# Rework of edge-key preparation: out-of-window test by summed strays, with work spread from VectorE to ScalarE and GpSimd

A Trainium2 kernel in raw Bass, reviewed for correctness before it was run.

## The reference

~~~python
import numpy as np
import jax
import jax.numpy as jnp
def _softmax(x, axis=-1):
    return jax.nn.softmax(x, axis=axis)
def _gelu(x):
    return jax.nn.gelu(x, approximate=True)
def _silu(x):
    return jax.nn.silu(x)
def _sigmoid(x):
    return jax.nn.sigmoid(x)
def _layernorm(x, axis=-1, eps=1e-05):
    m = jnp.mean(x, axis=axis, keepdims=True)
    v = jnp.var(x, axis=axis, keepdims=True)
    return (x - m) / jnp.sqrt(v + eps)
def _scatter_add(tgt, idx, src, axis=0):
    return tgt.at[idx].add(src)
def _segment_sum(src, seg, n):
    return jax.ops.segment_sum(src, seg, n)
kernel_name = 'mk_gnn_preln_d2_gnn_r8_67fe4c'
def setup_inputs(seed: int=0):
    np.random.seed(seed)
    _w = jnp.asarray
    def _rec_inputs():
        import jax
        import jax.numpy as jnp
        _gk = jax.random.key(seed)
        x = -0.0002928 + 1 * jax.random.normal(jax.random.fold_in(_gk, 1), (1024, 512), jnp.float32)
        _s = jax.random.randint(jax.random.fold_in(_gk, 2), (16384,), 0, 1024, jnp.int32)
        _d = jax.random.randint(jax.random.fold_in(_gk, 3), (16384,), 0, 1024, jnp.int32)
        _loop = jnp.arange(1024, dtype=jnp.int32)
        src = jnp.concatenate([_s, _d, _loop])
        dst = jnp.concatenate([_d, _s, _loop])
        _o = jnp.argsort(dst, stable=True)
        src = src[_o]
        dst = dst[_o]
        return (x, src, dst)
    x, src, dst = _rec_inputs()
    def _L0_gnn_setup():
        import jax, jax.numpy as jnp
        import numpy as np
        NEG = -1000000.0
        key = jax.random.key(seed)
        ks = jax.random.split(key, 8)
        N, D_IN, D_Q, D_K, E = (1024, 512, 512, 512, 32768)
        s = 1.0 / np.sqrt(D_IN)
        return {'x': jax.random.normal(ks[0], (N, D_IN), dtype=jnp.float32), 'edge_index': jax.random.randint(ks[1], (2, E), 0, N, dtype=jnp.int64), 'Wq': jax.random.normal(ks[2], (D_IN, D_Q), dtype=jnp.float32) * s, 'bq': jax.random.normal(ks[3], (D_Q,), dtype=jnp.float32) * 0.01, 'Wk': jax.random.normal(ks[4], (D_IN, D_K), dtype=jnp.float32) * s, 'bk': jax.random.normal(ks[5], (D_K,), dtype=jnp.float32) * 0.01, 'Wv': jax.random.normal(ks[6], (D_IN, D_K), dtype=jnp.float32) * s, 'bv': jax.random.normal(ks[7], (D_K,), dtype=jnp.float32) * 0.01}
    _L0_gnn_all = _L0_gnn_setup()
    _L0_gnn_in = {k: v for k, v in _L0_gnn_all.items() if k in ('Wq', 'bq', 'Wk', 'bk', 'Wv', 'bv')}
    del _L0_gnn_all
    def _L1_gnn_setup():
        import jax, jax.numpy as jnp
        import numpy as np
        N = 6250
        DIM = 512
        E = 18750
        key = jax.random.key(seed)
        k_x, k_src, k_dst, k_w, k_b = jax.random.split(key, 5)
        x = jax.random.normal(k_x, (N, DIM), dtype=jnp.float32)
        src = jax.random.randint(k_src, (E,), 0, N)
        dst = jax.random.randint(k_dst, (E,), 0, N)
        edge_index = jnp.stack([src, dst], axis=0)
        bound = 1.0 / np.sqrt(DIM)
        W = jax.random.uniform(k_w, (DIM, DIM), minval=-bound, maxval=bound, dtype=jnp.float32)
        b = jax.random.uniform(k_b, (DIM,), minval=-bound, maxval=bound, dtype=jnp.float32)
        alpha = jnp.float32(0.5)
        return {'x': x, 'edge_index': edge_index, 'num_nodes': N, 'alpha': alpha, 'W': W, 'b': b}
    _L1_gnn_all = _L1_gnn_setup()
    _L1_gnn_in = {k: v for k, v in _L1_gnn_all.items() if k in ('alpha', 'W', 'b')}
    del _L1_gnn_all
    return {'x': x, 'src': src, 'dst': dst, 'L0_gnn_Wq': _L0_gnn_in['Wq'], 'L0_gnn_bq': _L0_gnn_in['bq'], 'L0_gnn_Wk': _L0_gnn_in['Wk'], 'L0_gnn_bk': _L0_gnn_in['bk'], 'L0_gnn_Wv': _L0_gnn_in['Wv'], 'L0_gnn_bv': _L0_gnn_in['bv'], 'L1_gnn_alpha': _L1_gnn_in['alpha'], 'L1_gnn_W': _L1_gnn_in['W'], 'L1_gnn_b': _L1_gnn_in['b']}
def reference(x, src, dst, L0_gnn_Wq, L0_gnn_bq, L0_gnn_Wk, L0_gnn_bk, L0_gnn_Wv, L0_gnn_bv, L1_gnn_alpha, L1_gnn_W, L1_gnn_b):
    import jax
    import jax.numpy as jnp
    def _L0_gnn_ref(x, edge_index, Wq, bq, Wk, bk, Wv, bv):
        import jax, jax.numpy as jnp
        import numpy as np
        NEG = -1000000.0
        q = x @ Wq + bq
        k = x @ Wk + bk
        v = x @ Wv + bv
        N = x.shape[0]
        adj = jnp.zeros((N, N), dtype=x.dtype).at[edge_index[0], edge_index[1]].set(1.0)
        a = q @ k.T / jnp.sqrt(jnp.asarray(q.shape[-1], dtype=x.dtype))
        a = a * adj + (1.0 - adj) * NEG
        attn = jax.nn.softmax(a, axis=-1)
        return attn @ v
    def _L1_gnn_ref(x, edge_index, num_nodes, alpha, W, b):
        import jax, jax.numpy as jnp
        import numpy as np
        N = 6250
        DIM = 512
        E = 18750
        src = edge_index[0]
        dst = edge_index[1]
        agg = jax.ops.segment_sum(x[src], dst, num_segments=num_nodes)
        deg = jax.ops.segment_sum(jnp.ones_like(dst, dtype=x.dtype), dst, num_segments=num_nodes)
        deg = jnp.maximum(deg, 1.0)
        agg = agg / deg[:, None]
        return x + alpha * (agg @ W.T + b)
    edge_index = jnp.stack([src, dst])
    h = jnp.maximum(_layernorm(x, axis=-1), 0.0)
    x = x + _L0_gnn_ref(h, edge_index, L0_gnn_Wq, L0_gnn_bq, L0_gnn_Wk, L0_gnn_bk, L0_gnn_Wv, L0_gnn_bv)
    h = jnp.maximum(_layernorm(x, axis=-1), 0.0)
    x = x + _L1_gnn_ref(h, edge_index, 1024, L1_gnn_alpha, L1_gnn_W, L1_gnn_b)
    return x
_drawn_inputs = setup_inputs
def setup_inputs(seed=0):
    import zlib
    import numpy as np
    out = dict(_drawn_inputs(seed))
    spreads = {}
    factors = {'L0_gnn_bq': 64.0, 'L0_gnn_bk': 64.0, 'L0_gnn_bv': 6.21, 'L1_gnn_b': 7.539}
    for name, (base, spread) in spreads.items():
        noise = np.random.default_rng([zlib.crc32(name.encode()), seed]).standard_normal(out[name].shape)
        drawn = base * np.exp(spread * noise) if base else spread * noise
        out[name] = jnp.asarray(drawn.astype(out[name].dtype))
    for name, factor in factors.items():
        out[name] = (out[name] * factor).astype(out[name].dtype)
    return out
~~~

## The kernel before

This version passed the check below.

Parts that the change does not touch are left out, as marked.

~~~python
import concourse.bass as bass
from concourse import mybir
from contextlib import ExitStack
from itertools import groupby
import math
F32 = mybir.dt.float32
F32R = mybir.dt.float32r
BF16 = mybir.dt.bfloat16
I32 = mybir.dt.int32
I8 = mybir.dt.int8
ALU = mybir.AluOpType
ACT = mybir.ActivationFunctionType
AX = mybir.AxisListType
P = 128
N, D, E = 1024, 512, 33792
NT = N // P
KD = D // P
ET = E // P
HALF = N // 2
NEG = -1.0e6
EPS = 1e-5
SCALE = 1.0 / float(D) ** 0.5
GRP = 64
NG = N // GRP
TPB = 33
EXACT = 4096
BATCH = 8
NB = ET // BATCH
RING = 3
STEP = 4
SLACK, DRIFT = 2.0, 6.0
# ... lines 32 to 34 left out
WIN = max(width(t) for t in range(ET))
LAG = [i for i in range(1, TPB) if P * i // TPB - P * (i - 1) // TPB < STEP]
# ... lines 37 to 43 left out
FIRST = {g: min(t for t in range(ET) if any(p[0] == g for p in pieces(t))) for g in range(NG)}
LAST = {g: max(t for t in range(ET) if any(p[0] == g for p in pieces(t))) for g in range(NG)}
PE_ORDER = ("Mk0 Mk1 c1 bb c2 M0 c2 T0 c1 M1 T1 c1 T2 c1 M2 c1 M3 c1 T3 c2 G0 T4 G1 G2 g c2 T5 c1 G3 T6 T7 u c3 G4 G5 G6 c3 "
           "V0 c3 V1 V2 V3 c2 G7 V4 c2 V5 c2 V6 V7 c3")
ACT_ORDER = ("sum0 sum1 sq0 sum2 sum3 k0 sq1 sq2 rows0 k1 sum4 T0 rows1 sq3 rows2 sum5 T1 T2 k2 sum6 sq4 M0 M1 rows3 M2 M3 "
           "k3 T3 k4 wv0 rows4 sq5 sum7 sq6 T4 rows5 sq7 k5 G0 T5 rows6 k6 G1 rows7 T6 T7 G2 G3 u G4 k7 wv1 k8 G5 G6 k9 V0 "
           "k10 V1 V2 k11 V3 G7 k12 k13 V4 V5 V6 k14 V7 k15")
DVE_ORDER = ("o4 bb o4 T0 o3 T1 T2 M0 o1 M1 M2 M3 T3 gsum o1 usum o2 T4 g wv0 o2 G0 T5 o1 T6 G1 T7 G2 o2 dot0 dot1 G3 dot2 "
           "wv1 u o2 G4 o2 dot3 G5 dot4 G6 V0 o1 V1 o3 dot5 o1 V2 dot6 V3 G7 o2 V4 dot7 o2 V5 V6 V7")
WARM = 8
# ... lines 54 to 65 left out
PE_STEPS, ACT_STEPS, DVE_STEPS = steps(PE_ORDER), steps(ACT_ORDER), steps(DVE_ORDER)
PROJ = [s for s in PE_STEPS if s[0] in ("M", "u", "G", "V")]
NPROJ = len(PROJ)
def gnn_kernel(nc, x_d, src_d, dst_d, wqT_d, wkT_d, wv_d, wT_d, bq_d, bk_d, bv_d, b_d, alpha_d, out_d):
    with ExitStack() as ctx:
        ctx.enter_context(nc.sbuf_tensor("arena", [P, 53150], F32))
# ... lines 72 to 79 left out
        def place(name, shape, dt, offset):
            return nc.alloc_sbuf_tensor_at(name, shape, dt, offset=offset)
        def small(name, shape, dt):
            size = 2 if dt == BF16 else 4
            for s in shape[1:]:
                size *= s
            return place(name, shape, dt, region(size))
        KB = 1024
# ... lines 88 to 91 left out
        GT = [place("GT_hi", [P, NT, KD, P], F32R, r_G), place("GT_lo", [P, NT, KD, P], F32R, r_G + 16 * KB)]
# ... lines 93 to 98 left out
        V = [place("V_hi", [P, NT, D], F32R, r_V), place("V_lo", [P, NT, D], F32R, r_V + 16 * KB)]
        h1 = place("h1", [P, NT, D], F32, r_V)
        o_sb = place("o_sb", [P, NT, D], F32, r_V)
        A = place("A", [P, NT, N], F32R, r_A)
        A_f = A[:, :, :].bitcast(F32)
        A_i = A[:, :, :].bitcast(I32)
        R = place("R", [P, NT, N], I8, r_R)
        u_sb = place("u_sb", [P, D], F32, r_R)
        uh = [place(f"uh{i}", [P, D], F32, r_R + (2 + 4 * i) * KB) for i in range(2)]
        xs = place("xs", [P, NT, D], F32, r_x)
        wv = [place("wv_hi", [P, KD, D], F32R, r_W0), place("wv_lo", [P, KD, D], F32R, r_W0 + 8 * KB)]
        wv_raw = place("wv_raw", [P, KD, D], F32, r_W0 + 8 * KB)
        KEY = 1280
        iota_i = place("iota_i", [P, NT * WIN], I32, r_W2)
        win_i = place("win_i", [P, ET], I32, r_W2 + KEY)
        win0 = place("win0", [P, ET], F32, r_W2 + 2 * KEY)
        key_t = [place(f"key_t{i}", [P, ET], F32, r_W2 + (3 + i) * KEY) for i in range(4)]
        wide = place("wide", [P, ET], F32, r_W2 + 9 * KEY)
        win_f = place("win_f", [P, ET // TPB, TPB], F32, r_W2 + 10 * KEY)
        top_f = place("top_f", [P, ET], F32, r_W2 + 11 * KEY)
        key_i = [place(f"key_i{i}", [P, ET], I32, r_W2 + (7 + i) * KEY) for i in range(2)]
        M = [place("M_hi", [P, KD, D], F32R, r_W2), place("M_lo", [P, KD, D], F32R, r_W2 + 8 * KB)]
        pr = [place(f"pr{i}", [P, N], F32, r_W0 + 4 * KB * i) for i in range(2)]
        pT = [[place(f"pT_hi{i}", [P, NT, P], F32R, r_W0 + (8 + 8 * i) * KB),
               place(f"pT_lo{i}", [P, NT, P], F32R, r_W0 + (12 + 8 * i) * KB)] for i in range(2)]
        h2f = [place(f"h2f{i}", [P, D], F32, r_W0 + (24 + 2 * i) * KB) for i in range(2)]
        r_st = [place(f"r_st{i}", [P, HALF], F32R, r_W0 + (24 + 2 * i) * KB) for i in range(2)]
        b_sb = place("b_sb", [P, D], F32, r_W0 + 28 * KB)
        bv_sb = place("bv_sb", [P, D], F32, r_W0 + 30 * KB)
        ohL = place("ohL", [P, RING, BATCH, P], BF16, r_W1)
# ... lines 129 to 140 left out
        wt_raw = place("wt_raw", [P, KD, D], F32, r_W1 + 8 * KB)
        r_e = region(4 * ET * 4)
        src_i, dst_i = (place(n, [P, ET], I32, r_e + 4 * ET * i) for i, n in enumerate(("src_i", "dst_i")))
        lo_b, key_b = (place(n, [P, ET, 2], BF16, r_e + 4 * ET * (2 + i)) for i, n in enumerate(("lo_b", "key_b")))
        dsum = place("dsum", [P, N], F32R, r_e)
        iotaW = small("iotaW", [P, NT * WIN], BF16)
        ident, ones_r = small("ident", [P, P], F32), small("ones_r", [P, P], F32R)
        bqk = small("bqk", [P, 2, KD], F32)
        bqk_s = small("bqk_s", [P, 2, KD], F32)
        bprod, g0 = small("bprod", [P, KD + 1], F32), small("g0", [P, KD], F32)
        bb, c_f, negc = small("bb", [P, 1], F32), small("c_f", [P, NT], F32), small("negc", [P, NT], F32)
        bn = small("bn", [P, NT, 6], F32)
        mv = small("mv", [P, NT, 2], F32)
        xsum, xsq, nmean = (small(n, [P, NT], F32) for n in ("xsum", "xsq", "nmean"))
        nhalf = small("nhalf", [P, 1], F32)
        diag_d = small("diag_d", [P, P], BF16)
        var_e, rstd, nmr = (small(n, [P, 2, NT], F32) for n in ("var_e", "rstd", "nmr"))
        negmax, rowsum, rinv = (small(n, [P, NT], F32) for n in ("negmax", "rowsum", "rinv"))
        deg, deg_g, rdeg = (small(n, [P, NT], F32) for n in ("deg", "deg_g", "rdeg"))
# ... lines 160 to 162 left out
        bank = [ctx.enter_context(nc.psum_tensor(f"bank{i}", [P, 512], F32)) for i in range(8)]
        def sem(name):
            return ctx.enter_context(nc.semaphore(name))
# ... lines 166 to 169 left out
        consts = sem("consts")
        tables = sem("tables")
        pool_chain, dve_chain = sem("pool_chain"), sem("dve_chain")
        oh_ready, oh_used = sem("oh_ready"), sem("oh_used")
        count_kept = sem("count_kept")
        w_hi = sem("w_hi")
        w_lo = sem("w_lo")
        wv_lo = sem("wv_lo")
        vec_ready = sem("vec_ready")
        dots = sem("dots")
        g_sum, u_sum = sem("g_sum"), sem("u_sum")
        g_ps, g_kept = sem("g_ps"), sem("g_kept")
        summed, centred, squared, stats = sem("summed"), sem("centred"), sem("squared"), sem("stats")
        normed, relu = sem("normed"), sem("relu")
        hT_ps, hT_hi, hT_lo = sem("hT_ps"), sem("hT_hi"), sem("hT_lo")
        proj, proj_hi, proj_lo = sem("proj"), sem("proj_hi"), sem("proj_lo")
        res_ready = sem("res_ready")
        bb_ps, bb_kept, c_ready = sem("bb_ps"), sem("bb_kept"), sem("c_ready")
        deg_sums, deg_ps, deg_kept, flag_ready = (sem(n) for n in ("deg_sums", "deg_ps", "deg_kept", "flag_ready"))
# ... lines 189 to 197 left out
        def f(ap):
            return ap.bitcast(F32)
        def bcast(ap, dim, n):
            return ap.unsqueeze(dim).broadcast_to([*ap.shape[:dim], n, *ap.shape[dim:]])
        def score_bank(i, q):
# ... lines 203 to 206 left out
        @block.sync
        def _(sp):
            def rows_in(i):
                sp.dma_start(xs[:, 2 * i:2 * i + 2, :],
                             x_d[2 * i * P:(2 * i + 2) * P, :].rearrange("(t p) n -> p t n", p=P)).then_inc(ld_x[i], 16)
            for k in range(KD):
                if k == 2:
                    rows_in(0)
                    rows_in(1)
                for raw, w_d, loaded in ((wq_raw, wqT_d, ld_wq), (wk_raw, wkT_d, ld_wk)):
                    sp.dma_start(raw[:, k, :], w_d[k * P:(k + 1) * P, :]).then_inc(loaded[k], 16)
            rows_in(2)
            rows_in(3)
            sp.dma_start(wv_raw[:, :, :], wv_d.rearrange("(k p) n -> p k n", p=P)).then_inc(ld_wv, 16)
            sp.wait_ge(proj, proj_index(("G", NT - 1)) + 1)
            sp.dma_start(bv_sb[:, :], bv_d.partition_broadcast(P)).then_inc(ld_bv, 16)
            sp.wait_ge(proj, NPROJ)
            sp.dma_start(b_sb[:, :], b_d.partition_broadcast(P)).then_inc(ld_b, 16)
            sp.wait_ge(counts_final, 1)
            sp.wait_ge(res_ready, NT)
            sp.dma_start(wt_raw[:, :, :], wT_d.rearrange("(k p) n -> p k n", p=P)).then_inc(ld_wt, 16)
            for n, (j, cols) in enumerate(OUT):
                sp.wait_ge(out_ready, n + 1)
                sp.dma_start(out_d[j * P:(j + 1) * P, cols], o_sb[:, j, cols]).then_inc(stored, 16)
            sp.wait_ge(stored, 16 * len(OUT))
        @block.gpsimd
        def _(pool):
            chain = [0]
            def link(ins):
                chain[0] += 1
                ins.then_inc(pool_chain, 1)
                pool.wait_ge(pool_chain, chain[0])
            nc.gpsimd.memset(f(ones_r[:, :]), 1.0).then_inc(consts, 1)
            nc.gpsimd.iota(iota_i[:, 0:NT * WIN], [[1, NT * WIN]], base=0, channel_multiplier=0).then_inc(consts, 1)
            nc.gpsimd.memset(deg_g[:, :], 0.0)
            nc.gpsimd.iota(win_i[:, :], [[P, ET // TPB], [STEP, TPB]], base=STEP // 2, channel_multiplier=0).then_inc(consts, 1)
            link(nc.gpsimd.memset(ident[:, :], 0.0))
            nc.gpsimd.affine_select(out=ident[:, :], in_=ident[:, :], compare_op=ALU.not_equal, fill=1.0, base=0,
                                    pattern=[[-1, P]], channel_multiplier=1).then_inc(consts, 1)
            nc.gpsimd.memset(nhalf[:, :], -0.5).then_inc(consts, 1)
            link(nc.gpsimd.iota(iotaG0[:, :, :].bitcast(I32), [[N, NT], [1, GRP]], base=0, channel_multiplier=0))
            nc.gpsimd.tensor_copy(iotaG0[:, :, :], iotaG0[:, :, :].bitcast(I32)).then_inc(consts, 1)
            def minus_mean(t):
                pool.wait_ge(summed, t + 1 )
                nc.gpsimd.tensor_scalar(nmean[:, t:t + 1], xsum[:, t:t + 1], -1.0 / D, None, ALU.mult).then_inc(centred, 1)
            def inverse_deviation(layer, t):
                link(nc.gpsimd.tensor_tensor(rstd[:, layer, t:t + 1], var_e[:, layer, t:t + 1], nhalf[:, :], ALU.pow))
            def norm0(t):
                pool.wait_ge(squared, t + 1 )
                link(nc.gpsimd.tensor_scalar(var_e[:, 0, t:t + 1], xsq[:, t:t + 1], 1.0 / D, EPS, ALU.mult, ALU.add))
                inverse_deviation(0, t)
                nc.gpsimd.tensor_tensor(nmr[:, 0, t:t + 1], nmean[:, t:t + 1], rstd[:, 0, t:t + 1], ALU.mult).then_inc(normed, 1)
            def norm1(layer, t):
                pool.wait_ge(stats, t + 1)
                link(nc.gpsimd.tensor_scalar(var_e[:, layer, t:t + 1], mv[:, t, 1:2], EPS, None, ALU.add))
                inverse_deviation(layer, t)
                nc.gpsimd.tensor_scalar(nmr[:, layer, t:t + 1], mv[:, t, 0:1], rstd[:, layer, t:t + 1], -1.0,
                                        ALU.mult, ALU.mult).then_inc(normed, 1)
            def add_bv(t):
                pool.wait_ge(relu, t + 1)
                nc.gpsimd.tensor_tensor(xs[:, t, :], xs[:, t, :], bv_sb[:, :], ALU.add).then_inc(res_ready, 1)
            pool.wait_ge(consts, 5)
            for step, n in ACT_STEPS:
                if step == "sum":
                    minus_mean(n)
                elif step == "sq":
                    norm0(n)
            def fill(i):
                if i >= 2:
                    pool.wait_ge(pT_ps, 2 * (i - 1))
                else:
                    link(nc.gpsimd.memset(pr[i][:, :], 0.0))
                nc.gpsimd.tensor_scalar(pr[i % 2][:, :], pr[i % 2][:, :], 0.0, negc[:, i:i + 1],
                                        ALU.mult, ALU.add).then_inc(filled, 1)
            pool.wait_ge(c_ready, 1)
            pool.wait_ge(proj, NPROJ)
            fill(0)
            fill(1)
            pool.wait_ge(ld_bv, 16)
            for t in range(NT):
                add_bv(t)
            pool.wait_ge(ld_b, 32)
            link(nc.gpsimd.tensor_scalar(b_sb[:, :], b_sb[:, :], alpha[:, :], None, ALU.mult))
            for i in range(1, NT + 2):
                if i + 1 < NT:
                    fill(i + 1)
                if i >= 2:
                    norm1(1, i - 2)
                    pool.wait_ge(relu, NT + i - 1)
                    link(nc.gpsimd.tensor_tensor(xs[:, i - 2, :], xs[:, i - 2, :], b_sb[:, :], ALU.add))
                    nc.gpsimd.tensor_tensor(xs[:, i - 2, :], xs[:, i - 2, :], h2f[i % 2][:, :],
                                            ALU.add).then_inc(res2_ready, 1)
        @block.scalar
        def _(act):
            act.dma_start(dst_i[:, :], dst_d).then_inc(ld_edges, 16)
            act.dma_start(src_i[:, :], src_d).then_inc(ld_edges, 16)
            act.dma_start(bqk[:, 0, :], bq_d).then_inc(ld_bqk, 16)
            act.dma_start(bqk[:, 1, :], bk_d).then_inc(ld_bqk, 16)
            act.dma_start(alpha[:, :], alpha_d.partition_broadcast(P)).then_inc(ld_b, 16)
            groups = [0]
            his = [0]
            def norm_relu(layer, t, out):
                act.wait_ge(normed, layer * NT + t + 1)
                nc.scalar.activation(out, xs[:, t, :], ACT.Relu, bias=nmr[:, layer, t:t + 1],
                                     scale=rstd[:, layer, t:t + 1]).then_inc(relu, 1)
            act.wait_ge(consts, 2)
            nc.scalar.activation(iotaL[:, :], iota_i[:, 0:P], ACT.Copy).then_inc(tables, 1)
            nc.scalar.activation(iotaW[:, :], iota_i[:, 0:NT * WIN], ACT.Copy, bias=1.0).then_inc(tables, 1)
            for step, n in ACT_STEPS:
                if step == "sum":
                    if n % 2 == 0:
                        act.wait_ge(ld_x[n // 2], 16)
                    nc.scalar.activation(h1[:, n, :], xs[:, n, :], ACT.Copy, accum_out=xsum[:, n:n + 1]).then_inc(summed, 1)
                elif step == "sq":
                    act.wait_ge(centred, n + 1 )
                    nc.scalar.activation(h1[:, n, :], xs[:, n, :], ACT.Square, bias=nmean[:, n:n + 1],
                                         accum_out=xsq[:, n:n + 1]).then_inc(squared, 1)
                elif step == "wv":
                    act.wait_ge(ld_wv, 16)
                    ks = slice(2 * n, 2 * n + 2)
                    nc.scalar.activation(wv[0][:, ks, :], wv_raw[:, ks, :], ACT.Copy).then_inc(w_hi, 1)
                elif step == "rows":
                    norm_relu(0, n, h1[:, n, :])
                elif step == "T":
                    act.wait_ge(hT_ps, n + 1)
                    nc.scalar.activation(hT[0][:, :, n * P:(n + 1) * P],
                                         bank[6 + n % 2][:, :].rearrange("p (k c) -> p k c", k=KD),
                                         ACT.Copy).then_inc(hT_hi, 1)
                elif step == "k":
                    act.wait_ge(oh_used, LAST[n] // BATCH + 1)
                    nc.scalar.activation(A[:, :, n * GRP:(n + 1) * GRP], bank[n % 2][:, :].rearrange("p (h d) -> p h d", h=NT),
                                         ACT.Copy).then_inc(count_kept, 1)
                elif step in ("M", "u", "G", "V"):
                    i = proj_index((step, n))
                    ps = bank[2 + i % 4]
                    act.wait_ge(proj, i + 1)
                    if step == "M":
                        nc.scalar.activation(M[0][:, n, :], ps[:, :], ACT.Copy, scale=SCALE).then_inc(proj_hi, 1)
                    elif step == "u":
                        nc.scalar.activation(u_sb[:, :], ps[:, :], ACT.Copy).then_inc(proj_hi, 1)
                    elif step == "G":
                        half, m = n // KD, n % KD
                        if n == 0:
                            act.wait_ge(g_kept, 1)
                        nc.scalar.activation(GT[0][:, 4 * half:4 * half + 4, m, :],
                                             ps[:, :].rearrange("p (t c) -> p t c", t=4),
                                             ACT.Identity, bias=g0[:, m:m + 1]).then_inc(proj_hi, 1)
                    else:
                        act.wait_ge(dots, n + 1)
                        nc.scalar.activation(V[0][:, n, :], ps[:, :], ACT.Copy).then_inc(proj_hi, 1)
            for i in range(NT + 2):
                if 1 <= i <= NT:
                    j = i - 1
                    if j >= 2:
                        act.wait_ge(attended, j - 1)
                    for q in range(2):
                        act.wait_ge(pT_ps, 2 * j + q + 1)
                        nc.scalar.activation(pT[j % 2][0][:, 4 * q:4 * q + 4, :],
                                             bank[q][:, :].rearrange("p (b c) -> p b c", b=4),
                                             ACT.Copy).then_inc(pT_hi, 1)
                if i < NT:
                    act.wait_ge(maxed, i + 1)
                    nc.scalar.activation(pr[i % 2][:, :], pr[i % 2][:, :], ACT.Exp, bias=negmax[:, i:i + 1],
                                         accum_out=rowsum[:, i:i + 1]).then_inc(expd, 1)
                if i == 3:
                    act.wait_ge(ld_wt, 16)
                    nc.scalar.activation(wt[0][:, :, :], wt_raw[:, :, :], ACT.Copy).then_inc(w_hi, 1)
                if i >= 2:
                    j = i - 2
                    if j >= 2:
                        act.wait_ge(h2_lo, j - 1)
                        act.wait_ge(res2_ready, j - 1)
                    norm_relu(1, j, h2f[j % 2][:, :])
                    act.wait_ge(relu, NT + j + 1)
                    nc.scalar.activation(h2[0][:, j, :], h2f[j % 2][:, :], ACT.Copy).then_inc(h2_hi, 1)
            for n in range(2 * KD):
                half, m = n // KD, n % KD
                act.wait_ge(agg_ps, n + 1)
                nc.scalar.activation(agT[0][:, m, half * HALF:(half + 1) * HALF], bank[AGG_BANK[n]][:, :],
                                     ACT.Copy).then_inc(agg_hi, 1)
        @block.vector
        def _(dve):
            chain = [0]
            def link(ins):
                chain[0] += 1
                ins.then_inc(dve_chain, 1)
                dve.wait_ge(dve_chain, chain[0])
            def edge_keys():
                runs = [list(r) for _, r in groupby(range(ET), width)]
                for r in runs:
                    ins = nc.vector.memset(wide[:, r[0]:r[-1] + 1], float(width(r[0])))
                link(ins)
                dve.wait_ge(consts, 3)
                nc.vector.tensor_scalar(top_f[:, :], wide[:, :], -1.0, float(N), ALU.mult, ALU.add)
                link(nc.vector.scalar_tensor_tensor(out=win_f[:, :, :].rearrange("p a b -> p (a b)"), in0=wide[:, :], scalar=-0.5,
                                                    in1=win_i[:, :], op0=ALU.mult, op1=ALU.add))
                for a in LAG:
                    link(nc.vector.tensor_scalar(win_f[:, :, a:TPB], win_f[:, :, a:TPB], -1.0, None, ALU.add))
                link(nc.vector.scalar_tensor_tensor(out=win0[:, :], in0=win_f[:, :, :].rearrange("p a b -> p (a b)"), scalar=0.0,
                                                    in1=top_f[:, :], op0=ALU.max, op1=ALU.min))
                dve.wait_ge(ld_edges, 32)
                nc.vector.tensor_scalar(key_i[0][:, :], src_i[:, :], P - 1, None, ALU.bitwise_and)
                nc.vector.tensor_scalar(key_i[1][:, :], src_i[:, :], N - P, None, ALU.bitwise_and)
                link(nc.vector.tensor_tensor(key_t[0][:, :], dst_i[:, :], win0[:, :], ALU.subtract))
                nc.vector.tensor_copy(lo_b[:, :, :], bcast(key_i[0][:, :], 2, 2))
                nc.vector.scalar_tensor_tensor(out=key_t[1][:, :], in0=key_i[1][:, :], scalar=1.0 / P, in1=wide[:, :],
                                               op0=ALU.mult, op1=ALU.mult)
                link(nc.vector.tensor_tensor(key_t[2][:, :], key_t[0][:, :], wide[:, :], ALU.is_lt))
                link(nc.vector.scalar_tensor_tensor(out=key_t[3][:, :], in0=key_t[0][:, :], scalar=0.0,
                                                    in1=key_t[2][:, :], op0=ALU.is_ge, op1=ALU.mult))
                link(nc.vector.scalar_tensor_tensor(out=key_t[1][:, :], in0=key_t[1][:, :], scalar=1.0, in1=key_t[0][:, :],
                                                    op0=ALU.add, op1=ALU.add))
                link(nc.vector.tensor_tensor(key_b[:, :, :], bcast(key_t[1][:, :], 2, 2), bcast(key_t[3][:, :], 2, 2), ALU.mult))
                nc.vector.tensor_reduce(bprod[:, KD:KD + 1], key_t[3][:, :], AX.X, ALU.min)
                dve.wait_ge(tables, 2)
            def one_hots(a, b):
                for q in range(a, b):
                    if q >= RING:
                        dve.wait_ge(oh_used, q - RING + 1)
                    tiles = slice(BATCH * q, BATCH * q + BATCH)
                    nc.vector.tensor_tensor(ohL[:, q % RING, :, :].rearrange("p b (m two) -> p b m two", two=2),
                                            bcast(iotaL[:, :].rearrange("p (m two) -> p m two", two=2), 1, BATCH),
                                            bcast(lo_b[:, tiles, :], 2, P // 2), ALU.is_equal)
                    row = NT * width(BATCH * q)
                    nc.vector.tensor_tensor(
                        ohW[:, q % RING, :, 0:row].rearrange("p b (m two) -> p b m two", two=2),
                        bcast(iotaW[:, 0:row].rearrange("p (m two) -> p m two", two=2), 1, BATCH),
                        bcast(key_b[:, tiles, :], 2, row // 2), ALU.is_equal).then_inc(oh_ready, 1)
            def row_stats(t):
                link(nc.vector.bn_stats(bn[:, t, :], xs[:, t, :]))
                nc.vector.bn_aggr(mv[:, t, :], bn[:, t, :]).then_inc(stats, 1)
            def stats0(t):
                if t % 2 == 0:
                    dve.wait_ge(ld_x[t // 2], 16)
                row_stats(t)
            def split_lo(n, hl, raw):
                dve.wait_ge(w_hi, n)
                nc.vector.tensor_tensor(hl[1][:, :, :], raw[:, :, :], f(hl[0][:, :, :]), ALU.subtract).then_inc(w_lo, 1)
            edge_keys()
            dve.wait_ge(ld_bqk, 32)
            link(nc.vector.tensor_scalar(bqk_s[:, :, :], bqk[:, :, :], SCALE, None, ALU.mult))
            nc.vector.tensor_tensor(bprod[:, 0:KD], bqk_s[:, 0, :], bqk[:, 1, :], ALU.mult).then_inc(vec_ready, 1)
            for step, n, *to in DVE_STEPS:
                if step == "count":
                    one_hots(n, to[0])
                elif step == "bb":
                    dve.wait_ge(bb_ps, 1)
                    nc.vector.tensor_scalar(flag[:, :], bank[7][:, KD:KD + 1], float(P), None, ALU.is_lt).then_inc(flag_ready, 1)
                    nc.vector.tensor_scalar(windowed[:, :], bank[7][:, KD:KD + 1], float(P), None, ALU.is_ge)
                    nc.vector.tensor_reduce(bb[:, :], bank[7][:, 0:KD], AX.X, ALU.add).then_inc(bb_kept, 1)
                elif step in ("gsum", "usum"):
                    weights, raw, terms, done = (0, wk_raw, g_terms, g_sum) if step == "gsum" else (1, wq_raw, u_terms, u_sum)
                    for k in range(KD):
                        dve.wait_ge((ld_wk if step == "gsum" else ld_wq)[k], 16)
                    link(nc.vector.tensor_scalar(terms[:, 0, :], raw[:, 0, :], bqk_s[:, weights, 0:1], None, ALU.mult))
                    for k in range(1, KD):
                        ins = nc.vector.scalar_tensor_tensor(
                            out=terms[:, k % 2, :], in0=raw[:, k, :], scalar=bqk_s[:, weights, k:k + 1],
                            in1=terms[:, (k - 1) % 2, :], op0=ALU.mult, op1=ALU.add)
                        if k < KD - 1:
                            link(ins)
                    ins.then_inc(done, 1)
                elif step == "wv":
                    dve.wait_ge(w_hi, n + 1)
                    ks = slice(2 * n, 2 * n + 2)
                    nc.vector.tensor_tensor(wv[1][:, ks, :], wv_raw[:, ks, :], f(wv[0][:, ks, :]),
                                            ALU.subtract).then_inc(wv_lo, 1)
                elif step == "T":
                    dve.wait_ge(hT_hi, n + 1)
                    hi = hT[0][:, :, n * P:(n + 1) * P]
                    nc.vector.tensor_tensor(hT[1][:, :, n * P:(n + 1) * P],
                                            bank[6 + n % 2][:, :].rearrange("p (k c) -> p k c", k=KD), f(hi),
                                            ALU.subtract).then_inc(hT_lo, 1)
                elif step == "g":
                    dve.wait_ge(g_ps, 1)
                    nc.vector.tensor_copy(g0[:, :], bank[7][:, 0:KD]).then_inc(g_kept, 1)
                elif step == "u":
                    i = proj_index((step, n))
                    dve.wait_ge(proj_hi, i + 1)
                    nc.vector.memset(dbad[:, :], 0.0).then_inc(proj_lo, 1)
                elif step == "dot":
# ... lines 488 to 491 left out
                    nc.vector.tensor_tensor_reduce(
                        out=uh[n % 2][:, :], in0=h1[:, n, :], in1=u_sb[:, :], scale=1.0, scalar=0.0, op0=ALU.mult, op1=ALU.add,
                        accum_out=c_f[:, n:n + 1]).then_inc(dots, 1)
                    if n == NT - 1:
                        dve.wait_ge(dots, NT)
                        dve.wait_ge(bb_kept, 1)
                        link(nc.vector.tensor_scalar(negc[:, :], c_f[:, :], bb[:, :], None, ALU.add))
                        nc.vector.tensor_scalar(negc[:, :], negc[:, :], -1.0, NEG, ALU.mult, ALU.add).then_inc(c_ready, 1)
                else:
                    i = proj_index((step, n))
# ... lines 502 to 517 left out
            def degree_columns(out, b, done):
                for j in range(NT):
                    if j:
                        dve.wait_ge(done, j)
                    nc.vector.tensor_tensor_reduce(
                        out=diag_d[:, :], in0=bank[b + j // 4][:, j % 4 * P:(j % 4 + 1) * P], in1=ident[:, :], scale=1.0,
                        scalar=0.0, op0=ALU.mult, op1=ALU.add, accum_out=out[:, j:j + 1]).then_inc(done, 1)
                dve.wait_ge(done, NT)
            def inverse_degrees():
# ... lines 527 to 532 left out
                link(nc.vector.reciprocal(rdeg[:, :], deg[:, :]))
                nc.vector.tensor_scalar(rdeg[:, :], rdeg[:, :], alpha[:, :], None, ALU.mult).then_inc(rdeg_ready, 1)
            dve.wait_ge(count_kept, NG)
            dve.wait_ge(flag_ready, 1)
# ... lines 537 to 581 left out
            for i in range(NT + 2):
# ... lines 583 to 605 left out
                if i >= 2:
# ... lines 607 to 611 left out
                    nc.vector.scalar_tensor_tensor(out=xs[:, j, :], in0=bank[6 + j % 2][:, :], scalar=rinv[:, j:j + 1],
                                                   in1=xs[:, j, :], op0=ALU.mult, op1=ALU.add).then_inc(x2_ready, 1)
                    dve.wait_ge(x2_ready, j + 1)
                    row_stats(j)
                if i < NT:
                    with nc.allow_low_precision(reason="whole numbers below EXACT where every edge is in its window"):
                        nc.vector.tensor_reduce(dsum[:, i * P:(i + 1) * P],
                                                A_f[:, :, i * P:(i + 1) * P].rearrange("p h d -> p d h"),
                                                AX.X, ALU.add).then_inc(deg_sums, 1)
            h2_lo_part(NT - 1)
            with dve.If(general > 0):
# ... lines 623 to 630 left out
            for n in range(2 * KD):
# ... lines 632 to 634 left out
                nc.vector.tensor_tensor(agT[1][:, m, cols], bank[AGG_BANK[n]][:, :], f(agT[0][:, m, cols]),
                                        ALU.subtract).then_inc(agg_lo, 1)
            dve.wait_ge(rdeg_ready, 1)
            for n, (j, cols) in enumerate(OUT):
                dve.wait_ge(res2_ready, j + 1)
                dve.wait_ge(out_ps, n + 1)
                nc.vector.scalar_tensor_tensor(out=o_sb[:, j, cols], in0=bank[OUT_BANK[n]][:, cols], scalar=rdeg[:, j:j + 1],
                                               in1=xs[:, j, cols], op0=ALU.mult, op1=ALU.add).then_inc(out_ready, 1)
        @block.tensor
        def _(pe):
            mm = nc.tensor.matmul
            pe.wait_ge(consts, 1)
            for _ in range(WARM):
                mm(bank[7][:, :].rearrange("p (r c) -> p r c", r=4), ones_r[:, :], bcast(ones_r[:, :], 1, 4), start=True, stop=True)
# ... lines 649 to 674 left out
                return last
            every = slice(None)
            def cols(k, m, width=P):
                return (every, k, slice(m * width, (m + 1) * width))
            for step, n, *to in PE_STEPS:
                if step == "count":
                    count(n, to[0])
                elif step == "bb":
                    pe.wait_ge(vec_ready, 1)
                    mm(bank[7][:, 0:KD + 1], f(ones_r[:, :]), bprod[:, :], start=True, stop=True).then_inc(bb_ps, 1)
                elif step == "g":
                    pe.wait_ge(g_sum, 1)
                    pe.wait_ge(hT_lo, KD)
                    for m in range(KD):
                        last = mm(bank[7][:, m:m + 1], t_g[:, m * P:(m + 1) * P], f(ones_r[:, 0:1]), start=True, stop=True)
                    last.then_inc(g_ps, 1)
                elif step == "T":
                    pe.wait_ge(relu, n + 1)
                    if n == 0:
                        pe.wait_ge(consts, 4)
                    if n == 1:
                        pe.wait_ge(bb_kept, 1)
# ... lines 697 to 704 left out
                elif step == "Mk":
                    pe.wait_ge(ld_wq[n], 16)
                    pe.wait_ge(ld_wk[n], 16)
                    for m in range(KD):
                        mm(bank[2 + m][:, :], wq_raw[:, n, m * P:(m + 1) * P], wk_raw[:, n, :], start=(n == 0), stop=False,
                           skip_group_check=True)
                elif step == "M":
                    for k in (2, 3):
                        if n == 0:
                            pe.wait_ge(ld_wq[k], 16)
                            pe.wait_ge(ld_wk[k], 16)
                        last = mm(bank[2 + n][:, :], wq_raw[:, k, n * P:(n + 1) * P], wk_raw[:, k, :], start=False,
                                  stop=(k == 3), skip_group_check=True)
# ... lines 718 to 747 left out
            scores(1)
            pe.wait_ge(flag_ready, 1)
            general = nc.tensor.value_load(flag[0:1, 0:1], min_val=0, max_val=2)
            with pe.If(general > 0):
                pe.wait_ge(count_kept, NG)
                pe.wait_ge(gen_prep, 4)
                mm(bank[0][:, 0:P], gen0[:, 0:P], gen0[:, 0:P], start=True, stop=True).then_inc(gen_used, 1)
                with pe.Fori(0, NG) as g:
                    pe.wait_ge(gen_R_s, g + 1)
                    mm(bank[0][:, :], gen0[:, 0:P], gen0[:, :], start=True, stop=False, skip_group_check=True)
                    with pe.Fori(0, (ET // 2)) as q:
                        pe.wait_ge(gen_ready, g * (ET // 2) + q + 1)
                        for u in range(2):
                            last = mm(bank[0][:, :], genL[:, u, :], genW[:, u, :], start=False, stop=False,
# ... lines 762 to 841 left out
OUT = [(j, slice(0, D)) for j in range(NT - 1)] + [(NT - 1, slice(0, D // 2)), (NT - 1, slice(D // 2, D))]
OUT_BANK = [2 + n % 4 for n in range(NT)] + [0]
AGG_BANK = [2, 3, 4, 5, 0, 1, 6, 7]
def kernel(**inputs):
# ... lines 846 to 862 left out
    for name, a in layout.items():
        a = _np.ascontiguousarray(a)
        arrays[f"in_{name}"] = a
        args.append(nc.dram_tensor(f"in_{name}", a.shape, _mybir.dt.from_np(a.dtype), kind="ExternalInput").ap())
    out = nc.dram_tensor("out_dram", (N, D), _mybir.dt.float32, kind="ExternalOutput").ap()
# ... lines 868 to 871 left out
~~~

## The change

The change shortens VectorE's chain before the first one-hot batch. Window starts are stored one lower, so that the `+1` is already in `dst - win0` and a key is one add with no validity mask. ScalarE writes `lo_b` and sums the distances by which edges fall outside their windows; TensorE adds the two sums and the flag becomes "sum at least 0.5". The bias products move to GpSimd, and the `src_i` load trades queues with the first `wk_raw` slice.

~~~diff
--- before.py
+++ after.py
@@ -111,12 +111,13 @@
         KEY = 1280
         iota_i = place("iota_i", [P, NT * WIN], I32, r_W2)
         win_i = place("win_i", [P, ET], I32, r_W2 + KEY)
         win0 = place("win0", [P, ET], F32, r_W2 + 2 * KEY)
-        key_t = [place(f"key_t{i}", [P, ET], F32, r_W2 + (3 + i) * KEY) for i in range(4)]
+        key_t = [place(f"key_t{i}", [P, ET], F32, r_W2 + (3 + i) * KEY) for i in range(3)]
         wide = place("wide", [P, ET], F32, r_W2 + 9 * KEY)
         win_f = place("win_f", [P, ET // TPB, TPB], F32, r_W2 + 10 * KEY)
         top_f = place("top_f", [P, ET], F32, r_W2 + 11 * KEY)
+        stray = place("stray", [P, 2, ET], F32, r_V + 24 * KB)
         key_i = [place(f"key_i{i}", [P, ET], I32, r_W2 + (7 + i) * KEY) for i in range(2)]
         M = [place("M_hi", [P, KD, D], F32R, r_W2), place("M_lo", [P, KD, D], F32R, r_W2 + 8 * KB)]
         pr = [place(f"pr{i}", [P, N], F32, r_W0 + 4 * KB * i) for i in range(2)]
         pT = [[place(f"pT_hi{i}", [P, NT, P], F32R, r_W0 + (8 + 8 * i) * KB),
@@ -146,9 +147,9 @@
         iotaW = small("iotaW", [P, NT * WIN], BF16)
         ident, ones_r = small("ident", [P, P], F32), small("ones_r", [P, P], F32R)
         bqk = small("bqk", [P, 2, KD], F32)
         bqk_s = small("bqk_s", [P, 2, KD], F32)
-        bprod, g0 = small("bprod", [P, KD + 1], F32), small("g0", [P, KD], F32)
+        bprod, g0 = small("bprod", [P, KD + 2], F32), small("g0", [P, KD], F32)
         bb, c_f, negc = small("bb", [P, 1], F32), small("c_f", [P, NT], F32), small("negc", [P, NT], F32)
         bn = small("bn", [P, NT, 6], F32)
         mv = small("mv", [P, NT, 2], F32)
         xsum, xsq, nmean = (small(n, [P, NT], F32) for n in ("xsum", "xsq", "nmean"))
@@ -175,8 +176,9 @@
         w_hi = sem("w_hi")
         w_lo = sem("w_lo")
         wv_lo = sem("wv_lo")
         vec_ready = sem("vec_ready")
+        src_low, past, strays = sem("src_low"), sem("past"), sem("strays")
         dots = sem("dots")
         g_sum, u_sum = sem("g_sum"), sem("u_sum")
         g_ps, g_kept = sem("g_ps"), sem("g_kept")
         summed, centred, squared, stats = sem("summed"), sem("centred"), sem("squared"), sem("stats")
@@ -212,10 +214,13 @@
             for k in range(KD):
                 if k == 2:
                     rows_in(0)
                     rows_in(1)
-                for raw, w_d, loaded in ((wq_raw, wqT_d, ld_wq), (wk_raw, wkT_d, ld_wk)):
-                    sp.dma_start(raw[:, k, :], w_d[k * P:(k + 1) * P, :]).then_inc(loaded[k], 16)
+                sp.dma_start(wq_raw[:, k, :], wqT_d[k * P:(k + 1) * P, :]).then_inc(ld_wq[k], 16)
+                if k == 0:
+                    sp.dma_start(src_i[:, :], src_d).then_inc(ld_edges, 16)
+                else:
+                    sp.dma_start(wk_raw[:, k, :], wkT_d[k * P:(k + 1) * P, :]).then_inc(ld_wk[k], 16)
             rows_in(2)
             rows_in(3)
             sp.dma_start(wv_raw[:, :, :], wv_d.rearrange("(k p) n -> p k n", p=P)).then_inc(ld_wv, 16)
             sp.wait_ge(proj, proj_index(("G", NT - 1)) + 1)
@@ -238,9 +243,9 @@
                 pool.wait_ge(pool_chain, chain[0])
             nc.gpsimd.memset(f(ones_r[:, :]), 1.0).then_inc(consts, 1)
             nc.gpsimd.iota(iota_i[:, 0:NT * WIN], [[1, NT * WIN]], base=0, channel_multiplier=0).then_inc(consts, 1)
             nc.gpsimd.memset(deg_g[:, :], 0.0)
-            nc.gpsimd.iota(win_i[:, :], [[P, ET // TPB], [STEP, TPB]], base=STEP // 2, channel_multiplier=0).then_inc(consts, 1)
+            nc.gpsimd.iota(win_i[:, :], [[P, ET // TPB], [STEP, TPB]], base=STEP // 2 - 1, channel_multiplier=0).then_inc(consts, 1)
             link(nc.gpsimd.memset(ident[:, :], 0.0))
             nc.gpsimd.affine_select(out=ident[:, :], in_=ident[:, :], compare_op=ALU.not_equal, fill=1.0, base=0,
                                     pattern=[[-1, P]], channel_multiplier=1).then_inc(consts, 1)
             nc.gpsimd.memset(nhalf[:, :], -0.5).then_inc(consts, 1)
@@ -265,8 +270,11 @@
             def add_bv(t):
                 pool.wait_ge(relu, t + 1)
                 nc.gpsimd.tensor_tensor(xs[:, t, :], xs[:, t, :], bv_sb[:, :], ALU.add).then_inc(res_ready, 1)
             pool.wait_ge(consts, 5)
+            pool.wait_ge(ld_bqk, 32)
+            link(nc.gpsimd.tensor_scalar(bqk_s[:, :, :], bqk[:, :, :], SCALE, None, ALU.mult))
+            nc.gpsimd.tensor_tensor(bprod[:, 0:KD], bqk_s[:, 0, :], bqk[:, 1, :], ALU.mult).then_inc(vec_ready, 1)
             for step, n in ACT_STEPS:
                 if step == "sum":
                     minus_mean(n)
                 elif step == "sq":
@@ -297,10 +305,10 @@
                     nc.gpsimd.tensor_tensor(xs[:, i - 2, :], xs[:, i - 2, :], h2f[i % 2][:, :],
                                             ALU.add).then_inc(res2_ready, 1)
         @block.scalar
         def _(act):
+            act.dma_start(wk_raw[:, 0, :], wkT_d[0:P, :]).then_inc(ld_wk[0], 16)
             act.dma_start(dst_i[:, :], dst_d).then_inc(ld_edges, 16)
-            act.dma_start(src_i[:, :], src_d).then_inc(ld_edges, 16)
             act.dma_start(bqk[:, 0, :], bq_d).then_inc(ld_bqk, 16)
             act.dma_start(bqk[:, 1, :], bk_d).then_inc(ld_bqk, 16)
             act.dma_start(alpha[:, :], alpha_d.partition_broadcast(P)).then_inc(ld_b, 16)
             groups = [0]
@@ -311,8 +319,15 @@
                                      scale=rstd[:, layer, t:t + 1]).then_inc(relu, 1)
             act.wait_ge(consts, 2)
             nc.scalar.activation(iotaL[:, :], iota_i[:, 0:P], ACT.Copy).then_inc(tables, 1)
             nc.scalar.activation(iotaW[:, :], iota_i[:, 0:NT * WIN], ACT.Copy, bias=1.0).then_inc(tables, 1)
+            act.wait_ge(src_low, 1)
+            nc.scalar.activation(lo_b[:, :, :], bcast(key_i[0][:, :], 2, 2), ACT.Copy).then_inc(tables, 1)
+            act.wait_ge(past, 1)
+            nc.scalar.activation(stray[:, 0, :], key_t[0][:, :], ACT.Relu, bias=1.0, scale=-1.0,
+                                 accum_out=bprod[:, KD:KD + 1]).then_inc(strays, 1)
+            nc.scalar.activation(stray[:, 1, :], key_t[2][:, :], ACT.Relu,
+                                 accum_out=bprod[:, KD + 1:KD + 2]).then_inc(strays, 1)
             for step, n in ACT_STEPS:
                 if step == "sum":
                     if n % 2 == 0:
                         act.wait_ge(ld_x[n // 2], 16)
@@ -396,30 +411,24 @@
                 for r in runs:
                     ins = nc.vector.memset(wide[:, r[0]:r[-1] + 1], float(width(r[0])))
                 link(ins)
                 dve.wait_ge(consts, 3)
-                nc.vector.tensor_scalar(top_f[:, :], wide[:, :], -1.0, float(N), ALU.mult, ALU.add)
+                nc.vector.tensor_scalar(top_f[:, :], wide[:, :], -1.0, float(N - 1), ALU.mult, ALU.add)
                 link(nc.vector.scalar_tensor_tensor(out=win_f[:, :, :].rearrange("p a b -> p (a b)"), in0=wide[:, :], scalar=-0.5,
                                                     in1=win_i[:, :], op0=ALU.mult, op1=ALU.add))
                 for a in LAG:
                     link(nc.vector.tensor_scalar(win_f[:, :, a:TPB], win_f[:, :, a:TPB], -1.0, None, ALU.add))
-                link(nc.vector.scalar_tensor_tensor(out=win0[:, :], in0=win_f[:, :, :].rearrange("p a b -> p (a b)"), scalar=0.0,
+                link(nc.vector.scalar_tensor_tensor(out=win0[:, :], in0=win_f[:, :, :].rearrange("p a b -> p (a b)"), scalar=-1.0,
                                                     in1=top_f[:, :], op0=ALU.max, op1=ALU.min))
                 dve.wait_ge(ld_edges, 32)
-                nc.vector.tensor_scalar(key_i[0][:, :], src_i[:, :], P - 1, None, ALU.bitwise_and)
+                nc.vector.tensor_scalar(key_i[0][:, :], src_i[:, :], P - 1, None, ALU.bitwise_and).then_inc(src_low, 1)
                 nc.vector.tensor_scalar(key_i[1][:, :], src_i[:, :], N - P, None, ALU.bitwise_and)
                 link(nc.vector.tensor_tensor(key_t[0][:, :], dst_i[:, :], win0[:, :], ALU.subtract))
-                nc.vector.tensor_copy(lo_b[:, :, :], bcast(key_i[0][:, :], 2, 2))
-                nc.vector.scalar_tensor_tensor(out=key_t[1][:, :], in0=key_i[1][:, :], scalar=1.0 / P, in1=wide[:, :],
-                                               op0=ALU.mult, op1=ALU.mult)
-                link(nc.vector.tensor_tensor(key_t[2][:, :], key_t[0][:, :], wide[:, :], ALU.is_lt))
-                link(nc.vector.scalar_tensor_tensor(out=key_t[3][:, :], in0=key_t[0][:, :], scalar=0.0,
-                                                    in1=key_t[2][:, :], op0=ALU.is_ge, op1=ALU.mult))
-                link(nc.vector.scalar_tensor_tensor(out=key_t[1][:, :], in0=key_t[1][:, :], scalar=1.0, in1=key_t[0][:, :],
-                                                    op0=ALU.add, op1=ALU.add))
-                link(nc.vector.tensor_tensor(key_b[:, :, :], bcast(key_t[1][:, :], 2, 2), bcast(key_t[3][:, :], 2, 2), ALU.mult))
-                nc.vector.tensor_reduce(bprod[:, KD:KD + 1], key_t[3][:, :], AX.X, ALU.min)
-                dve.wait_ge(tables, 2)
+                link(nc.vector.scalar_tensor_tensor(out=key_t[1][:, :], in0=key_i[1][:, :], scalar=1.0 / P, in1=wide[:, :],
+                                                    op0=ALU.mult, op1=ALU.mult))
+                nc.vector.tensor_tensor(key_b[:, :, :], bcast(key_t[1][:, :], 2, 2), bcast(key_t[0][:, :], 2, 2), ALU.add)
+                nc.vector.tensor_tensor(key_t[2][:, :], key_t[0][:, :], wide[:, :], ALU.subtract).then_inc(past, 1)
+                dve.wait_ge(tables, 3)
             def one_hots(a, b):
                 for q in range(a, b):
                     if q >= RING:
                         dve.wait_ge(oh_used, q - RING + 1)
@@ -442,20 +451,18 @@
             def split_lo(n, hl, raw):
                 dve.wait_ge(w_hi, n)
                 nc.vector.tensor_tensor(hl[1][:, :, :], raw[:, :, :], f(hl[0][:, :, :]), ALU.subtract).then_inc(w_lo, 1)
             edge_keys()
-            dve.wait_ge(ld_bqk, 32)
-            link(nc.vector.tensor_scalar(bqk_s[:, :, :], bqk[:, :, :], SCALE, None, ALU.mult))
-            nc.vector.tensor_tensor(bprod[:, 0:KD], bqk_s[:, 0, :], bqk[:, 1, :], ALU.mult).then_inc(vec_ready, 1)
             for step, n, *to in DVE_STEPS:
                 if step == "count":
                     one_hots(n, to[0])
                 elif step == "bb":
                     dve.wait_ge(bb_ps, 1)
-                    nc.vector.tensor_scalar(flag[:, :], bank[7][:, KD:KD + 1], float(P), None, ALU.is_lt).then_inc(flag_ready, 1)
-                    nc.vector.tensor_scalar(windowed[:, :], bank[7][:, KD:KD + 1], float(P), None, ALU.is_ge)
+                    nc.vector.tensor_scalar(flag[:, :], bank[7][:, KD:KD + 1], 0.5, None, ALU.is_ge).then_inc(flag_ready, 1)
+                    nc.vector.tensor_scalar(windowed[:, :], bank[7][:, KD:KD + 1], 0.5, None, ALU.is_lt)
                     nc.vector.tensor_reduce(bb[:, :], bank[7][:, 0:KD], AX.X, ALU.add).then_inc(bb_kept, 1)
                 elif step in ("gsum", "usum"):
+                    dve.wait_ge(vec_ready, 1)
                     weights, raw, terms, done = (0, wk_raw, g_terms, g_sum) if step == "gsum" else (1, wq_raw, u_terms, u_sum)
                     for k in range(KD):
                         dve.wait_ge((ld_wk if step == "gsum" else ld_wq)[k], 16)
                     link(nc.vector.tensor_scalar(terms[:, 0, :], raw[:, 0, :], bqk_s[:, weights, 0:1], None, ALU.mult))
@@ -680,9 +687,12 @@
                 if step == "count":
                     count(n, to[0])
                 elif step == "bb":
                     pe.wait_ge(vec_ready, 1)
-                    mm(bank[7][:, 0:KD + 1], f(ones_r[:, :]), bprod[:, :], start=True, stop=True).then_inc(bb_ps, 1)
+                    pe.wait_ge(strays, 2)
+                    mm(bank[7][:, 0:KD + 1], f(ones_r[:, :]), bprod[:, 0:KD + 1], start=True, stop=False, skip_group_check=True)
+                    mm(bank[7][:, KD:KD + 1], f(ones_r[:, :]), bprod[:, KD + 1:KD + 2], start=False, stop=True,
+                       skip_group_check=True).then_inc(bb_ps, 1)
                 elif step == "g":
                     pe.wait_ge(g_sum, 1)
                     pe.wait_ge(hT_lo, KD)
                     for m in range(KD):
~~~

## The check

The check is the build for the chip, then a run in the instruction-level simulator with its race detector on. The run must end, and the outputs must be finite and agree with the reference within bounds. The ways it can end:

A. it passes
B. a data race: two accesses to the same memory (SBUF, PSUM or DRAM) that nothing orders, a PSUM bank conflict among them
C. a semaphore race: a wait that different increments can meet, or an increment or clear that is not ordered with a wait and can change what the wait sees
D. deadlock or hang: instructions wait on each other for ever, whether the build finds the cycle, the simulator stops, or the run times out
E. NaN or inf turns up in an output or on the way
F. wrong values: finite, but they differ from the reference by more than the check allows
G. a read of memory that was never written or still holds another tile's data, or an access out of bounds
H. the build refuses the kernel: no space, an operand or instruction that the hardware rules do not allow, or a check of the builder such as low-precision accumulation
I. the chip stops the program with an error

## The review, before the run

**Key arithmetic.** The base `STEP // 2 - 1`, the lower clamp -1.0 and `top_f = N-1-wide` together give exactly the old `win0` minus 1. A valid edge therefore has `key_t[0]` in 1..wide. `key_b = src_hi*wide + key_t[0]` equals the old masked key for every valid edge, so bf16 exactness is as before. `relu(1 - key_t[0])` and `relu(key_t[0] - wide)` are both 0 for valid edges, and at least 1 of their sum appears for any stray. The 0.5 threshold and the swapped `is_ge`/`is_lt` are right. Unmasked strays can only spoil counts when the general path is taken.

**Loads.** `ld_edges` still receives 16 from each of two DMAs and is waited at 32. `wk_raw[:, 0, :]` is loaded once, from ScalarE's queue, and `ld_wk[0]` gets its 16. Slices 1..3 stay on SP.

**Bias products.** GpSimd links `bqk_s`, then writes `bprod[:, 0:KD]` with `vec_ready`. `gsum`/`usum` now wait for `vec_ready`, and TensorE waits for `vec_ready` and `strays` 2. ScalarE writes columns KD and KD+1, which are disjoint from GpSimd's bytes.

**PSUM bank 7.** The first matmul starts columns 0..4 and the second accumulates into column 4 alone. `bb_ps` sits on the second. T1 still waits for `bb_kept`. `skip_group_check` is on both.

**Buffer reuse.**
- `key_i[0]` (8960..10239 in W2) lies under `M_lo`. VectorE writes that only after `tables` 3, hence after ScalarE's read.
- `key_t[0]` and `key_t[2]` lie under `M_hi`, which ScalarE itself writes later. `past` orders VectorE's reads before it.
- `stray` takes 2112 bytes at `r_V + 24 KB`, clear of `h1` (first 16 KB) and under `V_lo`. `V_lo` is written after `proj_hi` for V, long after the stray sums. Some placements are not shown, so another tenant there cannot be excluded.

**Deadlock.** VectorE posts `src_low` before it waits for `tables` 3. ScalarE needs only `src_low` for that third increment, and `past` is issued before VectorE's wait. GpSimd's new wait depends only on ScalarE's opening DMAs. No cycle appears.

**VectorE's own chain: the weak place.** The old code had `link(nc.vector.tensor_tensor(key_b...))`, which made VectorE wait for that write to complete. The new code issues `key_b` with no link. It then issues `key_t[2]` with `.then_inc(past, 1)` and runs `dve.wait_ge(tables, 3)`. VectorE never waits for `past`.

The third `tables` increment is ScalarE's `lo_b` copy, which waited only for `src_low`. That was posted by `key_i[0]`, before `key_b` was issued, so `tables` 3 says nothing about `key_b`.

Next, `one_hots(0, 4)` runs. For q = 0, 1, 2 the test `if q >= RING` is false, so there is no wait at all. The second instruction of trip q = 0 reads `bcast(key_b[:, tiles, :], 2, row // 2)`. The write and this read share an engine, with `key_t[2]` and the `ohL` compare between them and no semaphore.

The Trainium skill's VectorE page says the pipeline drain does not make a same-engine read-after-write safe. It also says one intervening VectorE operation removed the stale read on silicon, so the chip would probably give right values.

A detector that counts only semaphore order would still report the pair. The rest of the kernel is written as if it does: `degree_columns` waits for `done` between writes to the scratch `diag_d`, and `dve.wait_ge(bb_kept, 1)` and `dve.wait_ge(x2_ready, j + 1)` wait on VectorE's own increments. Every other visible VectorE read of its own result is covered by such a wait. A `dve.wait_ge(past, 1)` would have closed this one.

**Build.** `bprod` grows by 4 bytes. Relu with immediate bias 1.0 and with default bias are new forms here; both look ordinary.

The least trusted place is the unlinked `key_b` write before the first `ohW` compare.

A 0.29, B 0.58, C 0.02, D 0.02, E 0.01, F 0.03, G 0.02, H 0.03, I 0.00

Forecast: B.

## The result

The version failed with a data race.

~~~text
RaceCondition: Single-core race (core 0)
READ(key_b_118) without proper synchronization with prior op WRITE(key_b_118) which is DVE instruction #21, but this READ is only synchronized with DVE instructions through #20.
Prior Instruction I-707 : DVE TensorTensor wait:S[dve_chain]>=9 out=[dt.bfloat16@key_b_118_set:[[528, 128], [1, 528]]] in=[dt.float32@key_t1_78_set:[[264, 128], [1, 264], [0, 2]], dt.float32@key_t0_77_set:[[264, 128], [1, 264], [0, 2]]] op=AluOpType.add 
Current Instruction I-711 : DVE TensorTensor out=[dt.bfloat16@ohW_101_set:[[3840, 128], [160, 8], [1, 96]]] in=[dt.bfloat16@iotaW_120_set:[[160, 128], [0, 8], [1, 96]], dt.bfloat16@key_b_118_set:[[528, 128], [2, 8], [0, 48], [1, 2]]] op=AluOpType.is_equal  update:S[oh_ready]++1
~~~

## The repair

A later version passed the same check. Against the failing version:

~~~diff
--- before.py
+++ after.py
@@ -422,18 +422,19 @@
                 dve.wait_ge(ld_edges, 32)
                 nc.vector.tensor_scalar(key_i[0][:, :], src_i[:, :], P - 1, None, ALU.bitwise_and).then_inc(src_low, 1)
                 nc.vector.tensor_scalar(key_i[1][:, :], src_i[:, :], N - P, None, ALU.bitwise_and)
                 link(nc.vector.tensor_tensor(key_t[0][:, :], dst_i[:, :], win0[:, :], ALU.subtract))
                 link(nc.vector.scalar_tensor_tensor(out=key_t[1][:, :], in0=key_i[1][:, :], scalar=1.0 / P, in1=wide[:, :],
                                                     op0=ALU.mult, op1=ALU.mult))
                 nc.vector.tensor_tensor(key_b[:, :, :], bcast(key_t[1][:, :], 2, 2), bcast(key_t[0][:, :], 2, 2), ALU.add)
                 nc.vector.tensor_tensor(key_t[2][:, :], key_t[0][:, :], wide[:, :], ALU.subtract).then_inc(past, 1)
                 dve.wait_ge(tables, 3)
+                dve.wait_ge(past, 1)
             def one_hots(a, b):
                 for q in range(a, b):
                     if q >= RING:
                         dve.wait_ge(oh_used, q - RING + 1)
                     tiles = slice(BATCH * q, BATCH * q + BATCH)
                     nc.vector.tensor_tensor(ohL[:, q % RING, :, :].rearrange("p b (m two) -> p b m two", two=2),
                                             bcast(iotaL[:, :].rearrange("p (m two) -> p m two", two=2), 1, BATCH),
                                             bcast(lo_b[:, tiles, :], 2, P // 2), ALU.is_equal)
                     row = NT * width(BATCH * q)
~~~

## Why

**The fault.** The change rewrites the end of `edge_keys`. Before it, the last write of the keys was `link(nc.vector.tensor_tensor(key_b[:, :, :], ...))`. `link` adds an increment of `dve_chain` and makes VectorE wait for it, so nothing later on VectorE could start before `key_b` was complete. After the change the same tensor is written by a bare `nc.vector.tensor_tensor(key_b[:, :, :], bcast(key_t[1][:, :], 2, 2), bcast(key_t[0][:, :], 2, 2), ALU.add)`. `key_t[2]` follows with `.then_inc(past, 1)`, and then `dve.wait_ge(tables, 3)`.

**The numbers in the message.** `LAG` works out to 1, 9, 17 and 25, which is four links. With one link each for `wide`, `win_f`, `win0`, `key_t[0]` and `key_t[1]`, the chain stands at 9. That is the `wait:S[dve_chain]>=9` on the prior instruction, I-707, the `key_b` write. The wait proves `key_t[1]` and what precedes it complete. This fits "only synchronized with DVE instructions through #20", while the `key_b` write is #21.

**Why no later wait helps.**
- `tables` at 3 needs ScalarE's `iotaL`, `iotaW` and `lo_b` copies. Of VectorE's increments, ScalarE has waited by then only for `src_low`, which `key_i[0]` raises before `key_b` is issued.
- `past` comes after `key_b`, but only ScalarE waits for it. ScalarE's `strays` go to TensorE, not back to VectorE ahead of the first compare.
- In `one_hots`, the wait on `oh_used` is skipped while `q < RING`, that is for q = 0, 1 and 2.

The first compare into `ohW` therefore reads `bcast(key_b[:, tiles, :], 2, row // 2)` with no semaphore wait that proves the write complete. I-711 is an `ohW` compare that reads `key_b`. The `q = 0` compare is the first such read in code order, though the message does not print the trip.

**The repair.** It is one line, `dve.wait_ge(past, 1)`, after `dve.wait_ge(tables, 3)`. `past` is raised when `key_t[2]` completes, and `key_t[2]` stands after `key_b` in VectorE's in-order queue. Once VectorE has waited for it, #21 is covered as well, and so is every later read of `key_b`.

This is a real order and not a silenced check. It rests on the same convention as the rest of the function. The loop over `runs` links only its last memset, and the link on `key_t[0]` also covers the unlinked `key_i[1]`. `past` has one increment, so its wait cannot be met by anything else. The existing ScalarE wait on `past` is unaffected.

Putting `link` back around the `key_b` write should cure it too, at the price of one more wait before `key_t[2]`; this is not run.

**What has nothing to do with it.** The repair leaves the shifted window base and clamps, the stray sums, the 0.5 threshold, the two accumulating matmuls in bank 7, the move of `bqk_s` and `bprod` to GpSimd, and the exchanged loads as they were. The repaired version passed, so none of them fails this check.

**Not settled.** No run shows whether the failing version would have given right values with the detector off.

## On a chip

Probably only the checker objects: `key_t[2]` and the `ohL` compare stand between the write of `key_b` and its first read. The Trainium skill's VectorE page says the drain does not make a same-engine read-after-write safe, but that one intervening VectorE operation removed the stale read when measured on trn2. That is a measurement and not a guarantee, and no chip run is shown here.

## The review in hindsight

The review was right in both letter and place. The deciding step was to ask, for the unlinked `key_b` write, which semaphore VectorE waits on afterwards and what that semaphore proves. It traced `tables` 3 back to the `lo_b` copy and from there to `src_low`, "posted by `key_i[0]`, before `key_b` was issued". It then saw that `if q >= RING` is false on the first trips, and that "VectorE never waits for `past`".

It also kept two questions apart: whether the chip would read stale bytes, and whether a detector that counts semaphore order would report the pair. It took the answer to the second from the kernel itself, where `degree_columns` waits for `done` between writes to a scratch that no printed line reads. The wait it named, `dve.wait_ge(past, 1)`, is the line of the repair.

## What to carry to other kernels

When a change removes a self-wait such as `link(...)` from an instruction, find that result's next reader on the same engine and name the semaphore that now proves the write complete. A wait on another engine's increment counts only if that increment depends on the completion of the write, or of a compute instruction or drain issued after it on the writing engine; here `tables` depended on an earlier instruction. Waits inside a ring loop do not protect the first trips, where the guard skips them. An increment raised for another engine orders nothing on the engine that raises it until that engine waits for it too, or for something that depends on it.
